# A change to a kernel

A Trainium2 kernel in Tile. Each change is traced through the code before it is run; then its result is given, and at the end why.

## The inputs

From the reference program:

~~~python
kernel_name = 'mk_seq_preln_d2_jaxref_r8_d3afc8'
~~~

The reference program's inputs, by name, type and shape:

~~~text
L0_attn_x: float32 [8, 512, 128]
L0_attn_wq: float32 [128, 16, 64]
L0_attn_bq: float32 [16, 64]
L0_attn_wk: float32 [128, 16, 64]
L0_attn_bk: float32 [16, 64]
L0_attn_wv: float32 [128, 16, 64]
L0_attn_bv: float32 [16, 64]
L0_attn_wo: float32 [16, 64, 128]
L0_attn_bo: float32 [128]
L0_ffn_w_gate: float32 [352, 128]
L0_ffn_w_up: float32 [352, 128]
L0_ffn_w_down: float32 [128, 352]
L1_attn_Wq: float32 [128, 16, 8]
L1_attn_Wk: float32 [128, 16, 8]
L1_attn_Wv: float32 [128, 16, 8]
L1_attn_Wout: float32 [16, 8, 128]
L1_ffn_norm_w: float32 [128]
L1_ffn_w1: float32 [512, 128]
L1_ffn_w3: float32 [512, 128]
L1_ffn_w2: float32 [128, 512]
L1_ffn_gate_w: float32 [8, 128]
L1_ffn_a1: float32 [8, 16, 128]
L1_ffn_b1: float32 [8, 512, 16]
L1_ffn_a3: float32 [8, 16, 128]
L1_ffn_b3: float32 [8, 512, 16]
L1_ffn_a2: float32 [8, 16, 512]
L1_ffn_b2: float32 [8, 128, 16]
~~~

## The kernel

This version passes the check below. Parts that the changes do not touch are left out, as marked.

~~~python
from contextlib import ExitStack
import concourse.bass as bass
import concourse.tile as tile
from concourse import mybir
from concourse._compat import with_exitstack
from concourse.bass import ts
from concourse.masks import make_identity
F32 = mybir.dt.float32
F32R = mybir.dt.float32r
BF16 = mybir.dt.bfloat16
U32 = mybir.dt.uint32
AF = mybir.ActivationFunctionType
ALU = mybir.AluOpType
AX = mybir.AxisListType
P = 128
NB = 8
S = 512
NT = S // P
D = 128
HD0 = 1024
NC0 = HD0 // P
FF = 352
FP = 384
NF0 = FP // P
H1 = 16
NG = 4
E = 8
R = 16
FM = 512
NFM = FM // P
VW = 10
NEG = -1.0e30
class View:
    def __init__(self, buf, shape, path=()):
        self.buf, self.shape, self.path = buf, tuple(shape), path
    def _new(self, shape, *step):
        return View(self.buf, shape, (*self.path, step))
    def __getitem__(self, key):
        keys = key if isinstance(key, tuple) else (key,)
        shape, at = [], 0
        for k in keys:
            n = self.shape[at]
            if isinstance(k, slice):
                shape.append(len(range(*k.indices(n))))
            elif not isinstance(k, int):
                shape.append(k.size)
            at += 1
        return self._new((*shape, *self.shape[at:]), "__getitem__", (key,), {})
    def rearrange(self, pattern, **sizes):
        left, right = pattern.split("->")
        asked, at = dict(sizes), 0
        for group in _groups(left):
            n, free = self.shape[at], []
            for name in group:
                if name in sizes:
                    n //= sizes[name]
                else:
                    free.append(name)
            for name in free:
                sizes[name] = n
            at += 1
        shape = []
        for group in _groups(right):
            n = 1
            for name in group:
                n *= sizes[name]
            shape.append(n)
        return self._new(shape, "rearrange", (pattern,), asked)
    def unsqueeze(self, d):
        return self._new((*self.shape[:d], 1, *self.shape[d:]), "unsqueeze", (d,), {})
    def to_broadcast(self, shape):
        return self._new(shape, "to_broadcast", (list(shape),), {})
    def bitcast(self, dtype):
        return self._new(self.shape, "bitcast", (dtype,), {})
    def real(self):
        v = self.buf.place
        for name, a, k in self.path:
            v = getattr(v, name)(*a, **k)
        return v
def _groups(side):
    out, inside = [], None
    for word in side.replace("(", " ( ").replace(")", " ) ").split():
        if word == "(":
            inside = []
        elif word == ")":
            out.append(inside)
            inside = None
        elif inside is None:
            out.append([word])
        else:
            inside.append(word)
    return out
class Buf:
    def __init__(self, tag=None, place=None):
        self.tag, self.place = tag, place
        self.writer, self.readers = None, []
        self.first, self.users = None, {}
class Step:
    def __init__(self, number, engine, lane):
        self.number, self.engine, self.rank, self.lane = number, engine, 0.0, lane
        self.calls, self.needs, self.takes, self.uses = [], {}, [], {}
        self.cost, self.slow = 0.0, 0.0
        self.start = self.end = None
class Plan:
    HOP = {"tensor": 0.25, "vector": 0.12, "scalar": 0.12, "gpsimd": 0.15, "sync": 0.2}
    def __init__(self, nc):
        self.nc, self.steps, self.open = nc, [], None
        self.lane, self.tags = None, {}
        self.engines = {n: Engine(self, n) for n in (*self.HOP, "either")}
    def tag(self, name, places):
        self.tags[name] = list(places)
    def tile(self, tag, shape):
        buf = Buf(tag)
        place = self.tags[tag][0]
        v = View(buf, place.shape)
        whole = list(place.shape[1:])
        n, have = 1, 1
        for s in shape[1:]:
            n *= s
        for s in whole:
            have *= s
        if list(shape[1:]) != whole:
            if len(whole) > 1:
                names = " ".join(f"a{i}" for i in range(len(whole)))
                v = v.rearrange(f"p {names} -> p ({names})")
            if n != have:
                v = v[:, 0:n]
            if len(shape) > 2:
                names = [f"b{i}" for i in range(len(shape) - 1)]
                v = v.rearrange(
                    f"p ({' '.join(names)}) -> p {' '.join(names)}", **dict(zip(names, shape[1:]))
                )
        return v[0 : shape[0]] if shape[0] != P else v
    def fixed(self, place):
        return View(Buf(place=place), place.shape)
    def one_go(self):
        return OneGo(self)
    def together(self):
        return Together(self)
    def span(self, lane, low, high):
        return Span(self, lane, low, high)
    def add(self, engine, method, a, k):
        step = self.open
        if step is None:
            step = Step(len(self.steps), engine, self.lane)
            self.steps.append(step)
        elif step.engine is None:
            step.engine = engine
        assert step.engine == engine
        out = [k["out"]] if "out" in k else [a[0]]
        ins = [x for x in (*a[0 if "out" in k else 1 :], *k.values()) if isinstance(x, View)]
        if k.get("accum_out") is not None:
            out.append(k["accum_out"])
        step.calls.append((method, a, k))
        fast = "vector" if engine == "either" else engine
        if method is not None:
            step.cost += cost(fast, method, out[0], ins, a, k)
        if engine == "either":
            step.slow += cost("gpsimd", method, out[0], ins, a, k)
        for v in ins:
            if all(v is not o for o in out) and isinstance(v, View):
                self.reads(step, v.buf)
        for v in out:
            if isinstance(v, View):
                self.writes(step, v.buf)
    def reads(self, step, buf):
        assert buf.writer is not None or buf.tag is None
        if buf.writer is not None and buf.writer is not step:
            step.needs[buf.writer] = True
        buf.readers.append(step)
        self.used(step, buf)
    def writes(self, step, buf):
        for s in (buf.writer, *buf.readers):
            if s is not None and s is not step:
                step.needs[s] = True
        buf.writer, buf.readers = step, []
        if buf.first is None and buf.tag is not None:
            buf.first = step
            step.takes.append(buf)
        self.used(step, buf)
    def used(self, step, buf):
        buf.users[step] = True
        step.uses[buf] = True
    def ordered(self):
# ... lines 185 to 197 left out
        for s in self.steps:
            if not left[s]:
                waiting[s.engine].append(s)
        turns = {}
        for s in sorted(self.steps, key=lambda s: (s.rank, s.number), reverse=True):
# ... lines 203 to 207 left out
        while done < len(self.steps):
            for e in self.HOP:
                while busy[e] <= now:
                    best, kept = None, set()
                    shared = waiting["either"] if e in ("vector", "gpsimd") else []
                    ready = [s for s in (*waiting[e], *shared) if ready_at[s] <= now]
                    for s in sorted(ready, key=lambda s: (s.rank, s.number)):
# ... lines 215 to 243 left out
                    for n in then[s]:
# ... lines 245 to 247 left out
                        if not left[n]:
                            waiting[n.engine].append(n)
            times = [t for t, _, _ in ends if t > now]
            times += [busy[e] for e in self.HOP if busy[e] > now]
# ... lines 252 to 267 left out
    def issue(self):
        for s in self.ordered():
            for b in s.takes:
                b.place = self.tags[b.tag][self.slots[b]]
            e = getattr(self.nc, s.engine)
            for method, a, k in s.calls:
                if method is None:
                    continue
                a = [x.real() if isinstance(x, View) else x for x in a]
                k = {n: x.real() if isinstance(x, View) else x for n, x in k.items()}
                getattr(e, method)(*a, **k)
class OneGo:
    def __init__(self, plan):
        self.plan = plan
    def __enter__(self):
        p = self.plan
        assert p.open is None
        p.open = Step(len(p.steps), None, p.lane)
        p.steps.append(p.open)
    def __exit__(self, *_):
        self.plan.open = None
class Together:
    def __init__(self, plan):
        self.plan = plan
    def __enter__(self):
        self.first = len(self.plan.steps)
    def __exit__(self, *_):
        some = self.plan.steps[self.first :]
        for s in some[1:]:
            for n in s.needs:
                if n not in some:
                    some[0].needs[n] = True
class Span:
    def __init__(self, plan, lane, low, high):
        self.plan, self.lane, self.low, self.high = plan, lane, low, high
    def __enter__(self):
        self.plan.lane = self.lane
        self.first = len(self.plan.steps)
    def __exit__(self, *_):
        steps = self.plan.steps[self.first :]
        total, done = sum(s.cost for s in steps) or 1.0, 0.0
        for s in steps:
            s.rank = self.low + (self.high - self.low) * done / total
            done += s.cost
class Nc:
    def __init__(self, plan):
        for name, engine in plan.engines.items():
            setattr(self, name, engine)
class Engine:
    def __init__(self, plan, name):
        self.plan, self.name = plan, name
    def __getattr__(self, method):
        return lambda *a, **k: self.plan.add(self.name, method, a, k)
def _free(v):
    n = 1
    for s in v.shape[1:]:
        n *= s
    return n
def cost(engine, method, out, ins, a, k):
    n = _free(out)
    wide = max([n] + [_free(v) for v in ins])
    if engine == "tensor":
        if method == "transpose":
            return 0.17
        lhs, rhs = (list(a) + [k.get("lhsT"), k.get("rhs")])[1:3]
        rows, cols, n = lhs.shape[0], _free(lhs), _free(rhs)
        if BF16 in (getattr(lhs, "dtype", None), getattr(rhs, "dtype", None)):
            return 0.08
        if rows < 64:
            return 0.12 + n * 0.25e-3
        if cols < 64:
            return 0.04 + n * 0.48e-3
        return 0.03 + n * 2.1e-3
    if engine == "vector":
        if method == "reciprocal":
            return 0.06 + n * 6.42e-3
        if method == "tensor_scalar":
            return 0.15 + n * 0.6e-3
        if method == "bn_stats":
            return 0.28
        return 0.15 + wide * 1.07e-3
    if engine == "scalar":
        at_each = [k.get(w) for w in ("bias", "scale")]
        return 0.16 + wide * 0.83e-3 + sum(
            t for v, t in zip(at_each, (0.1, 0.13)) if v is not None and not isinstance(v, float)
        )
    if engine == "gpsimd":
        if method == "affine_select":
            return 0.45
        if method == "memset":
            return 0.15
        if k.get("op") == ALU.pow or ALU.pow in a:
            return 1.15
        return 0.12 + n * 2.4e-3
    return 0.66
LANES = ("linear", "fp4", "attention", "experts")
SBUF = (
    ("x", [P, NT, D], 5, F32),
    *((f"st {lane}", [P, NT, 6], 1, F32) for lane in LANES),
    *((f"mv {lane}", [P, NT, 2], 2, F32) for lane in LANES),
    *((f"s4 {lane}", [P, NT], 12, F32) for lane in LANES),
    ("s1", [P, 1], 8, F32),
    ("xn", [P, NT, D], 1, F32),
    ("xnT", [P, S], 1, F32),
    ("ex", [P, S], 3, F32),
    ("kf", [P, S], 2, F32),
    ("qf", [P, S], 5, F32),
    ("v", [P, S], 2, F32),
    ("z", [P, S], 2, F32),
    ("wk_o", [P, D], 5, F32),
    ("xf", [P, NT, D], 2, F32),
    ("xfT", [P, S], 1, F32),
    ("half", [P, 512], 2, F32),
    ("sc", [P, 44], 4, F32),
    ("qa", [P, 704], 2, F32),
    ("h", [P, 2, FF], 2, F32),
    ("hq", [P, 2, FP], 2, F32),
    ("hqT", [P, NF0, P], 2, F32),
    ("xa", [P, NT, D], 1, F32),
    ("xr", [P, NT, D], 1, F32),
    ("xaT", [P, S], 1, F32),
    ("qk", [P, 2, S], 2, F32R),
    ("on", [P, NT, D], 1, F32),
    ("oT", [P, NT, P], 1, F32),
    ("mx", [P, NT, 4], 3, F32),
    ("m2", [P, NT, 4, 2], 2, F32R),
    ("mr", [8, S], 1, F32R),
    ("rz", [P, NT * 4], 2, F32),
    ("pr", [P, 2, S], 4, F32),
    ("tT", [P, S], 1, F32),
    ("pb", [P, NT, E], 1, F32),
    ("mk", [P, 2, S], 1, BF16),
    ("top", [P, 2, NT], 1, F32),
# ... lines 401 to 408 left out
def block_kernel(
    ctx: ExitStack,
    tc: tile.TileContext,
    x: bass.AP,
    wq: bass.AP,
# ... lines 414 to 438 left out
):
    dev = tc.nc
    plan = Plan(dev)
    PSUM = bass.MemoryType.PSUM
    const = ctx.enter_context(tc.tile_pool(name="const", bufs=1))
    sums = ctx.enter_context(tc.tile_pool(name="sums", bufs=1, space=PSUM))
    def places(name, shape, count, dtype=F32, pool=None):
        plan.tag(name, [
            (pool or const).tile(list(shape), dtype, name=f"{name}_{i}", tag=f"{name}_{i}")
            for i in range(count)
        ])
    places("pair", [P, 2, 512], 2, pool=sums)
    places("mid", [P, 512], 1, pool=sums)
    places("ahead", [P, 512], 3, pool=sums)
    for name, shape, count, dtype in SBUF:
        places(name, shape, count, dtype)
    def load(name, src, queue=dev.sync):
        t = const.tile(list(src.shape), F32, name=name, tag=name)
        queue.dma_start(t, src)
        return t
    def load_x(b):
        t = plan.tile("x", [P, NT, D])
        if b == 0:
            plan.add("sync", None, (t,), {})
        else:
            plan.engines["sync"].dma_start(t, x[b].rearrange("(t p) d -> p t d", p=P))
        return t
    dev.sync.dma_start(plan.tags["x"][0], x[0].rearrange("(t p) d -> p t d", p=P))
    bqkv_sb = load("bqkv_sb", bqkv)
    wk_sb = load("wk_sb", wk)
    wv_sb = load("wv_sb", wv)
    wq_sb = load("wq_sb", wq)
    wo_sb = load("wo_sb", wo.rearrange("(c p) o -> p c o", p=P), dev.scalar)
    bo_sb = load("bo_sb", bo.rearrange("(o i) -> o i", i=1), dev.scalar)
    wst = plan.tags["um"][0].rearrange("p a b s -> p (a b s)")[:, 0 : 3 * NF0 * D].rearrange(
        "p (i c d) -> p i c d", i=3, c=NF0
    )
    dev.gpsimd.memset(wst[:, 0:2, 2, :], 0.0)
    dev.gpsimd.memset(wst[:, 2, 2, :], 0.0)
    for i, w in enumerate((w_gate, w_up)):
        dev.sync.dma_start(wst[:, i, 0:2, :], w[0:256].rearrange("(c p) d -> p c d", p=P))
        dev.sync.dma_start(wst[0:96, i, 2, :], w[256:FF])
    dev.sync.dma_start(wst[:, 2].rearrange("p c d -> p (c d)")[:, 0:FF], w_down)
    wide = plan.tags["act"][0].rearrange("p i (h c) -> p i h c", c=32)
    for i, w in enumerate((aq, ak)):
        dev.sync.dma_start(wide[:, i], w.rearrange("d (h c) -> d h c", c=32))
    aqk_sb = const.tile([P, 2, H1, 8], F32, name="aqk_sb", tag="aqk_sb")
    dev.gpsimd.tensor_copy(aqk_sb, wide[:, :, :, 0:8])
    aq_sb, ak_sb = (aqk_sb[:, i].rearrange("p h c -> p (h c)") for i in range(2))
    av_sb = load("av_sb", av)
# ... lines 489 to 501 left out
    ident = const.tile([P, P], F32, name="ident", tag="ident")
    make_identity(dev, ident)
    ident16 = const.tile([P, P], BF16, name="ident16", tag="ident16")
    dev.vector.tensor_copy(ident16, ident)
    mask_q = const.tile([P, P], BF16, name="mask_q", tag="mask_q")
    dev.gpsimd.memset(mask_q, 0.0)
    dev.gpsimd.affine_select(
        out=mask_q, in_=mask_q, pattern=[[-1, P]], compare_op=ALU.is_ge,
        fill=NEG, base=0, channel_multiplier=1,
    )
    neghalf = const.tile([P, NT], F32, name="neghalf", tag="neghalf")
    dev.gpsimd.memset(neghalf, -0.5)
    rank = const.tile([P, NT, E], F32, name="rank", tag="rank")
    for e in range(E):
        dev.gpsimd.memset(rank[:, :, e : e + 1], float(E - e))
    bqk1_sb = const.tile([P, 2, NC0], F32, name="bqk1_sb", tag="bqk1_sb")
    dev.vector.tensor_scalar(bqk1_sb, bqkv_sb[:, 0:2, :], 1.0, None, ALU.add)
    eps_sb = const.tile([P, 1], F32, name="eps_sb", tag="eps_sb")
    dev.gpsimd.memset(eps_sb, 1e-6)
    vas = [const.tile([P, NT, H1, VW], F32, name=f"va{i}", tag=f"va{i}") for i in range(2)]
    for t in vas:
        dev.gpsimd.memset(t, 0.0)
        dev.gpsimd.memset(t[:, :, :, 8:9], 1.0)
    NKT = 4
    kTs = [const.tile([P, S], F32R, name=f"kT{i}", tag=f"kT{i}") for i in range(NKT)]
    qTs = [const.tile([P, S], F32R, name=f"qT{i}", tag=f"qT{i}") for i in range(NKT)]
    for t in kTs:
        dev.vector.tensor_scalar(t, wq_sb[:, 0:S], 0.0, 1.0, ALU.mult, ALU.add)
    wT = const.tile([P, 3, NF0, P], F32, name="wT", tag="wT")
    nc = Nc(plan)
    vas = [plan.fixed(t) for t in vas]
    kTs = [plan.fixed(t) for t in kTs]
    qTs = [plan.fixed(t) for t in qTs]
    wT = plan.fixed(wT)
    memory = ctx.enter_context(tc.tile_pool(name="memory", bufs=1, space=bass.MemoryType.DRAM))
    stacks = [
        plan.fixed(memory.tile([2, 4, P, S], F32, name=f"stacks{i}", tag=f"stacks{i}"))
        for i in range(2)
    ]
    wst = plan.fixed(wst)
    one_go, together, new = plan.one_go, plan.together, plan.tile
    xs = {}
    def rsqrt_plus(src, eps):
        t = new(f"s4 {plan.lane}", [P, NT])
        nc.vector.tensor_scalar(t, src, eps, None, ALU.add)
        o = new(f"s4 {plan.lane}", [P, NT])
        nc.gpsimd.tensor_tensor(o, t, neghalf, ALU.pow)
        return o
    def ln_stats(xt):
        st = new(f"st {plan.lane}", [P, NT, 6])
        mv = new(f"mv {plan.lane}", [P, NT, 2])
        for t in range(NT):
            nc.vector.bn_stats(st[:, t, :], xt[:, t, :])
        for t in range(NT):
            nc.vector.bn_aggr(mv[:, t, :], st[:, t, :])
        return mv, rsqrt_plus(mv[:, :, 1], 1e-5)
    def ln_apply(dst, xt, mv, rstd):
        off = new(f"s4 {plan.lane}", [P, NT])
        nc.vector.scalar_tensor_tensor(off, mv[:, :, 0], -1.0, rstd, ALU.mult, ALU.mult)
        for t in range(NT):
            nc.scalar.activation(
                dst[:, t, :], xt[:, t, :], AF.Identity,
                bias=off[:, t : t + 1], scale=rstd[:, t : t + 1],
            )
    def transposed(src, n, tag):
        pt = new(tag, [P, 512])
        with one_go():
            for t in range(n):
                nc.tensor.transpose(pt[:, ts(t, P)], src[:, t, :], ident)
        return pt[:, 0 : n * P]
    def normed_T(xt, tag, xn_tag, xnT_tag):
        xn = new(xn_tag, [P, NT, D])
        ln_apply(xn, xt, *ln_stats(xt))
        xnT = new(xnT_tag, [P, S])
        nc.scalar.copy(xnT, transposed(xn, NT, tag))
        return xnT
    def swish(dst, gate, up):
        half = new("half", [P, up.shape[1]])
        nc.scalar.activation(dst, gate, AF.Tanh, scale=0.5)
        nc.scalar.activation(half, up, AF.Copy, scale=0.5)
        nc.vector.scalar_tensor_tensor(dst, dst, 1.0, gate, ALU.add, ALU.mult)
        nc.either.tensor_tensor(dst, dst, half, ALU.mult)
    def linear_attention(b):
        xnT = normed_T(xs[b], "ahead", "xn", "xnT")
        def feature(c, i, w, tag, **accum):
            pw = new("ahead", [P, S])
            nc.tensor.matmul(pw, w[:, ts(c, P)], xnT, start=True, stop=True)
            ex, f = new("ex", [P, S]), new(tag, [P, S])
            nc.scalar.activation(ex, pw, AF.Exp, bias=bqkv_sb[:, i, c : c + 1])
            nc.scalar.activation(f, pw, AF.Identity, bias=bqk1_sb[:, i, c : c + 1])
            nc.vector.tensor_scalar(ex, ex, -1.0, 1.0, ALU.add, ALU.add)
            nc.vector.scalar_tensor_tensor(f, ex, 1.0, f, ALU.min, ALU.max, **accum)
            return f
        def products(c):
            ks, kv = new("s1", [P, 1]), new("s1", [P, 1])
            kf = feature(c, 1, wk_sb, "kf", accum_out=ks)
            pw = new("ahead", [P, S])
            nc.tensor.matmul(pw, wv_sb[:, ts(c, P)], xnT, start=True, stop=True)
            v = new("v", [P, S])
            nc.scalar.activation(v, pw, AF.Identity, bias=bqkv_sb[:, 2, c : c + 1])
            qf = feature(c, 0, wq_sb, "qf")
            z = new("z", [P, S])
            nc.scalar.activation(z, qf, AF.Identity, bias=eps_sb, scale=ks)
            nc.vector.scalar_tensor_tensor(v, v, 1.0, kf, ALU.mult, ALU.mult, accum_out=kv)
            for part in (slice(0, 256), slice(256, S)):
                nc.vector.reciprocal(z[:, part], z[:, part])
            nc.either.tensor_tensor(qf, qf, z, ALU.mult)
            wk_o = new("wk_o", [P, D])
            nc.scalar.activation(wk_o, wo_sb[:, c, :], AF.Copy, scale=kv)
            return wk_o, qf
        y = new("qf", [P, S])
        for half in range(2):
            pairs = [products(c) for c in range(4 * half, 4 * half + 4)]
            po = new("ahead", [P, S])
            with together():
                for i, (wk_o, qz) in enumerate(pairs):
                    nc.tensor.matmul(po, wk_o, qz, start=(i == 0), stop=(i == 3))
            if half == 0:
                nc.scalar.activation(y, po, AF.Identity, bias=bo_sb)
            else:
                nc.vector.tensor_tensor(y, po, y, ALU.add)
        g = new("z", [P, S])
        nc.scalar.activation(g, y, AF.Square)
        nc.vector.tensor_scalar(g, g, 0.044715, 1.0, ALU.mult, ALU.add)
        nc.either.tensor_tensor(g, g, y, ALU.mult)
        nc.scalar.activation(g, g, AF.Tanh, scale=0.7978845608028654)
        nc.vector.scalar_tensor_tensor(g, g, 1.0, y, ALU.add, ALU.mult)
        pt = transposed(g.rearrange("p (t d) -> p t d", t=NT), NT, "ahead")
        xf = xs[b].rearrange("p t d -> p (t d)")
        nc.vector.scalar_tensor_tensor(xf, pt, 0.5, xf, ALU.mult, ALU.add)
    def quantised(dst, src):
        rows = dst.shape[1]
        n = src.shape[1]
        nb = n // 16
# ... lines 636 to 639 left out
        m = new("qa", [P, n])
        nc.vector.tensor_reduce(sc, src3, AX.X, ALU.max, apply_absolute_value=True)
        nc.vector.tensor_scalar(sc, sc, 1.0 / 6.0, 1e-12, ALU.mult, ALU.max)
        nc.vector.reciprocal(rs, sc)
        nc.vector.tensor_scalar(rs, rs, 1.0 - 2.0 ** -24, None, ALU.mult)
        nc.either.tensor_tensor(
            a.rearrange("p (k i) -> p k i", i=16), src3,
            rs.unsqueeze(2).to_broadcast([P, nb, 16]), ALU.mult,
        )
        nc.vector.tensor_scalar(
# ... lines 650 to 661 left out
    def fp4_weights():
        for i in range(3):
            wqt = new("hq", [P, NF0, D])
            quantised(
                wqt.rearrange("p (w c) (k i) -> p w (c k) i", w=1, i=16),
                wst[:, i].rearrange("p c d -> p (c d)"),
            )
            nc.scalar.copy(
                wT[:, i].rearrange("p c m -> p (c m)"), transposed(wqt, NF0, "ahead")
            )
    def fp4_feed_forward(b):
# ... lines 673 to 680 left out
        for half in range(2):
            h = new("h", [P, 2, FF])
            for j in range(2):
                t = 2 * half + j
                pgu = [new("ahead", [P, FF]) for _ in range(2)]
                with one_go():
                    for i in range(2):
                        nc.tensor.matmul(
                            pgu[i], xqT[:, ts(t, P)],
                            wT[:, i].rearrange("p c m -> p (c m)")[:, 0:FF],
                            start=True, stop=True,
                        )
                swish(h[:, j, :], *pgu)
            hq = new("hq", [P, 2, FP])
            nc.gpsimd.memset(hq[:, :, FF:FP], 0.0)
            quantised(
                hq[:, :, 0:FF].rearrange("p t (k i) -> p t k i", i=16),
# ... lines 698 to 700 left out
            for j in range(2):
                hqT = new("hqT", [P, NF0, P])
                nc.scalar.copy(
                    hqT.rearrange("p c m -> p (c m)"),
                    transposed(
                        hq[:, j, :].rearrange("p (c m) -> p c m", c=NF0), NF0, "ahead"
                    ),
                )
                hqTs.append(hqT)
            pd = new("ahead", [P, 2, D])
            with together():
                for j in range(2):
                    for c in range(NF0):
                        nc.tensor.matmul(
                            pd[:, j, :], hqTs[j][:, c, :], wT[:, 2, c, :],
                            start=(c == 0), stop=(c == NF0 - 1),
                        )
            some = xs[b][:, 2 * half : 2 * half + 2, :]
            nc.vector.tensor_tensor(some, pd, some, ALU.add)
    def projected(b):
        xnT = normed_T(xs[b], "mid", "xa", "xaT")
        pqk = new("pair", [P, 2, S])
        nc.tensor.matmul(pqk[:, 0, :], aq_sb, xnT, start=True, stop=True)
        nc.tensor.matmul(pqk[:, 1, :], ak_sb, xnT, start=True, stop=True)
        upper, lower = new("qk", [P, 2, S]), new("qk", [P, 2, S])
        nc.scalar.copy(upper, pqk)
        nc.vector.tensor_tensor(lower, pqk, upper.bitcast(F32), ALU.subtract)
        pv = new("mid", [P, S])
        with one_go():
            for t in range(NT):
                nc.tensor.matmul(
                    pv[:, ts(t, P)], xnT[:, ts(t, P)], av_sb, start=True, stop=True
                )
        nc.scalar.copy(
            vas[b % 2].rearrange("p t h c -> p (t h) c")[:, :, 0:8],
            pv.rearrange("p (k c) -> p k c", c=8),
        )
        for c in range(4):
            with one_go():
                for which, half in enumerate((c // 2, c % 2)):
                    nc.sync.dma_start(
                        stacks[b % 2][which, c], (upper, lower)[half].bitcast(F32)[:, which, :]
                    )
    def duo(ts_, n, i):
        return ts_[(2 * n + i) % NKT]
    def duo(ts_, n, i):
        return ts_[(2 * n + i) % NKT]
    def spread(n):
        rows = 32 * (n % NG)
        for i in range(2):
            with one_go():
                for h in range(2):
                    mine = slice(rows + 16 * i + 8 * h, rows + 16 * i + 8 * h + 8)
                    for which, dst in enumerate((qTs, kTs)):
                        nc.sync.dma_start(
                            duo(dst, n, i).bitcast(F32)[64 * h : 64 * h + 32, :],
                            stacks[n // NG % 2][which, :, mine, :],
                        )
    def largest(n, t, i, mx):
        w = (t + 1) * P
        psc = new("pair", [P, 2, 512])
        with one_go():
            for h in range(2):
                rows = slice(64 * h, 64 * h + 32)
                nc.tensor.matmul(
                    psc[:, h, 0:w], duo(qTs, n, i)[rows, ts(t, P)], duo(kTs, n, i)[rows, 0:w],
                    start=True, stop=False,
                )
            for h in range(2):
                nc.tensor.matmul(psc[:, h, ts(t, P)], ident16, mask_q, start=False, stop=True)
        nc.vector.tensor_reduce(
            mx[:, t, 2 * i : 2 * i + 2], psc[:, :, 0:w], AX.X, ALU.max, negate=True
        )
    def to_queries(n, mx):
        m2 = new("m2", [P, NT, 4, 2])
        nc.vector.tensor_copy(m2[:, :, :, 0], mx)
        nc.vector.tensor_tensor(m2[:, :, :, 1], mx, m2.bitcast(F32)[:, :, :, 0], ALU.subtract)
        pt = new("mid", [P, S])
        with one_go():
            for t in range(NT):
                nc.tensor.transpose(
                    pt[0:8, ts(t, P)], m2.bitcast(F32)[:, t].rearrange("p j k -> p (j k)"), ident
                )
        mr = new("mr", [8, S])
        nc.scalar.copy(mr, pt[0:8, :])
        with one_go():
            for j in range(4):
                h = j % 2
                nc.sync.dma_start(
                    duo(qTs, n, j // 2).bitcast(F32)[64 * h + 32 : 64 * h + 34, :],
                    mr.bitcast(F32)[2 * j : 2 * j + 2, :],
                )
    def scores(n, t, i):
        w = S - t * P
        psc = new("pair", [P, 2, 512])
        with one_go():
            for h in range(2):
                rows = slice(64 * h, 64 * h + 34)
                nc.tensor.matmul(
                    psc[:, h, 0:w], duo(kTs, n, i)[rows, ts(t, P)],
                    duo(qTs, n, i)[rows, t * P : S], start=True, stop=True,
                )
        pr = new("pr", [P, 2, S])
        nc.scalar.activation(pr[:, :, 0:w], psc[:, :, 0:w], AF.Exp, scale=8.0 ** -0.5)
        nc.gpsimd.affine_select(
            out=pr[:, :, 0:P], in_=pr[:, :, 0:P], pattern=[[0, 2], [1, P]],
            compare_op=ALU.is_ge, fill=0.0, base=0, channel_multiplier=-1,
        )
        return pr
    def group(n, on):
        b, g = n // NG, n % NG
        more = n + 1 < NG * NB
        if more:
            begin(n + 1)
            mx = new("mx", [P, NT, 4])
        po = new("mid", [P, S])
        for t in range(NT):
            prs = []
            for i in range(2):
                if more:
                    largest(n + 1, t, i, mx)
                prs.append(scores(n, t, i))
            with one_go():
                for j in range(4):
                    nc.tensor.matmul(
                        po[32 * j : 32 * j + VW, t * P : S], vas[b % 2][:, t, 4 * g + j, :],
                        prs[j // 2][:, j % 2, 0 : S - t * P],
                        start=(t == 0), stop=(t == NT - 1),
                    )
        if more:
            to_queries(n + 1, mx)
        oT = new("oT", [P, NT, P])
        nc.scalar.copy(oT.rearrange("p t q -> p (t q)"), po)
        pt = transposed(oT, NT, "mid").rearrange("p (k c) -> p k c", c=32)
        rz = new("rz", [P, NT * 4])
        nc.vector.reciprocal(rz, pt[:, :, 8])
        nc.vector.tensor_tensor(
            on.rearrange("p t (h c) -> p t h c", c=8)[:, :, 4 * g : 4 * g + 4, :],
            pt.rearrange("p (t j) c -> p t j c", t=NT)[:, :, :, 0:8],
            rz.rearrange("p (t j) -> p t j", t=NT).unsqueeze(3).to_broadcast([P, NT, 4, 8]),
            ALU.mult,
        )
    def to_model(b, on):
        onT = new("oT", [P, NT, P]).rearrange("p t q -> p (t q)")
        nc.scalar.copy(onT, transposed(on, NT, "mid"))
        pa = new("mid", [P, NT, D])
        with one_go():
            for t in range(NT):
                nc.tensor.matmul(
                    pa[:, t, :], onT[:, ts(t, P)], aout_sb, start=True, stop=True
                )
        nc.vector.tensor_tensor(xs[b], pa, xs[b], ALU.add)
    def begin(n):
        if n % NG == 0:
            projected(n // NG)
        spread(n)
    def causal_attention(b):
        on = new("on", [P, NT, D])
        for n in range(NG * b, NG * b + NG):
            group(n, on)
        to_model(b, on)
    def first_maxima():
        begin(0)
        mx = new("mx", [P, NT, 4])
        for t in range(NT):
            for i in range(2):
                largest(0, t, i, mx)
        to_queries(0, mx)
    given = {}
    def routed(b):
        mv, rstd = ln_stats(xs[b])
        ms = new(f"s4 {plan.lane}", [P, NT])
        nc.vector.tensor_tensor(ms, rstd, rstd, ALU.mult)
        nc.vector.tensor_tensor(ms, ms, mv[:, :, 1], ALU.mult)
        rr = rsqrt_plus(ms, 1e-6)
        nc.vector.tensor_tensor(rr, rr, rstd, ALU.mult)
        nx = new("xr", [P, NT, D])
        ln_apply(nx, xs[b], mv, rr)
        tT = new("tT", [P, S])
        nc.scalar.activation(tT, transposed(nx, NT, "ahead"), AF.Copy, scale=nw_sb)
        pg = new("ahead", [P, NT, E])
        with one_go():
            for t in range(NT):
                nc.tensor.matmul(pg[:, t, :], tT[:, ts(t, P)], gw_sb, start=True, stop=True)
        def per_expert(v):
            return v.unsqueeze(2).to_broadcast([P, NT, E])
        def reduced(src, op):
            o = new(f"s4 {plan.lane}", [P, NT])
            nc.vector.tensor_reduce(o, src, AX.X, op)
            return o
        pb = new("pb", [P, NT, E])
        nc.vector.tensor_tensor(pb, pg, per_expert(reduced(pg, ALU.max)), ALU.subtract)
        nc.scalar.activation(pb, pb, AF.Exp)
        gs = reduced(pb, ALU.add)
        nc.vector.reciprocal(gs, gs)
        nc.vector.tensor_tensor(pb, pb, per_expert(gs), ALU.mult)
        mk = new("mk", [P, 2, S])
        top = new("top", [P, 2, NT])
        for k in range(2):
            nc.vector.tensor_reduce(top[:, k, :], pb, AX.X, ALU.max)
            oh = new("oh", [P, NT, E])
            nc.vector.tensor_tensor(oh, pb, per_expert(top[:, k, :]), ALU.is_equal)
            nc.vector.tensor_tensor(oh, oh, rank, ALU.mult)
            nc.vector.tensor_tensor(oh, oh, per_expert(reduced(oh, ALU.max)), ALU.is_equal)
            if k == 0:
                nc.vector.scalar_tensor_tensor(pb, oh, -2.0, pb, ALU.mult, ALU.add)
# ... lines 907 to 971 left out
        for half in range(2):
# ... lines 973 to 1016 left out
    def heads(w):
        z = np.zeros((D, H1, 32), w.dtype)
        z[:, :, :8] = w
        return z.reshape(D, H1 * 32)
    bias = np.stack([v[f"L0_attn_b{c}"].reshape(NC0, P).T for c in "qkv"], axis=1)
# ... lines 1022 to 1051 left out
def kernel(**inputs):
# ... lines 1053 to 1057 left out
    for i, a in enumerate(_laid_out(inputs)):
        a = np.ascontiguousarray(a)
        arrays[f"in_{i}"] = a
        args.append(
            nc.dram_tensor(f"in_{i}", a.shape, mybir.dt.from_np(a.dtype), kind="ExternalInput").ap()
        )
    args.append(nc.dram_tensor("out_0", (NB, S, D), F32, kind="ExternalOutput").ap())
# ... lines 1065 to 1068 left out
~~~

## The check

Each version is built for the chip and then run in the instruction-level simulator with its race detector on. The run must end, and the outputs must be finite and agree with the reference within bounds. A version can fail by a data race, a semaphore race, a deadlock, NaN or inf, wrong values, a read of memory that it has not written, or a refusal by the build. The simulator fills memory that was never written with NaN and refuses most reads of bytes that still belong to an earlier tile. Tile gives a tile its slot at its first write; tiles of one tag take their slots in the order in which the code first writes them, while other ready work may be reordered; a deadlock over slots is found when the kernel is built.

## Change 1, to the kernel above

~~~diff
--- before.py
+++ after.py
@@ -102,7 +102,7 @@
         self.cost, self.slow = 0.0, 0.0
         self.start = self.end = None
 class Plan:
-    HOP = {"tensor": 0.25, "vector": 0.12, "scalar": 0.12, "gpsimd": 0.15, "sync": 0.2}
+    HOP = {"tensor": 0.1, "vector": 0.1, "scalar": 0.1, "gpsimd": 0.1, "sync": 0.2}
     def __init__(self, nc):
         self.nc, self.steps, self.open = nc, [], None
         self.lane, self.tags = None, {}
@@ -318,6 +318,7 @@
         self.plan, self.name = plan, name
     def __getattr__(self, method):
         return lambda *a, **k: self.plan.add(self.name, method, a, k)
+DENSE = 1.1
 def _free(v):
     n = 1
     for s in v.shape[1:]:
@@ -328,52 +329,57 @@
     wide = max([n] + [_free(v) for v in ins])
     if engine == "tensor":
         if method == "transpose":
-            return 0.17
+            return 0.12
         lhs, rhs = (list(a) + [k.get("lhsT"), k.get("rhs")])[1:3]
         rows, cols, n = lhs.shape[0], _free(lhs), _free(rhs)
         if BF16 in (getattr(lhs, "dtype", None), getattr(rhs, "dtype", None)):
             return 0.08
-        if rows < 64:
-            return 0.12 + n * 0.25e-3
+        if rows == 32:
+            return 0.055 + n * 0.125e-3
+        if rows <= 64:
+            return 0.09 + n * 0.25e-3
+        if n < 16:
+            return 0.2
         if cols < 64:
-            return 0.04 + n * 0.48e-3
-        return 0.03 + n * 2.1e-3
+            return 0.035 + n * 0.42e-3
+        return DENSE * (0.04 + n * 1.66e-3)
     if engine == "vector":
         if method == "reciprocal":
-            return 0.06 + n * 6.42e-3
+            return 0.06 + n * 6.3e-3
         if method == "tensor_scalar":
-            return 0.15 + n * 0.6e-3
+            return 0.14 + n * 0.57e-3
         if method == "bn_stats":
-            return 0.28
-        return 0.15 + wide * 1.07e-3
+            return 0.21
+        return 0.12 + wide * 1.05e-3
     if engine == "scalar":
         at_each = [k.get(w) for w in ("bias", "scale")]
-        return 0.16 + wide * 0.83e-3 + sum(
-            t for v, t in zip(at_each, (0.1, 0.13)) if v is not None and not isinstance(v, float)
+        return 0.13 + wide * 0.79e-3 + sum(
+            t for v, t in zip(at_each, (0.05, 0.1)) if v is not None and not isinstance(v, float)
         )
     if engine == "gpsimd":
         if method == "affine_select":
-            return 0.45
+            return 0.42
         if method == "memset":
-            return 0.15
+            return 0.12
         if k.get("op") == ALU.pow or ALU.pow in a:
             return 1.15
-        return 0.12 + n * 2.4e-3
-    return 0.66
+        return 0.1 + n * 2.3e-3
+    return 0.62
 LANES = ("linear", "fp4", "attention", "experts")
 SBUF = (
     ("x", [P, NT, D], 5, F32),
     *((f"st {lane}", [P, NT, 6], 1, F32) for lane in LANES),
     *((f"mv {lane}", [P, NT, 2], 2, F32) for lane in LANES),
-    *((f"s4 {lane}", [P, NT], 12, F32) for lane in LANES),
+    *((f"s4 {lane}", [P, NT], 10, F32) for lane in LANES),
     ("s1", [P, 1], 8, F32),
     ("xn", [P, NT, D], 1, F32),
     ("xnT", [P, S], 1, F32),
-    ("ex", [P, S], 3, F32),
+    ("ex", [P, S], 2, F32),
     ("kf", [P, S], 2, F32),
     ("qf", [P, S], 5, F32),
     ("v", [P, S], 2, F32),
-    ("z", [P, S], 2, F32),
+    ("z", [P, S], 3, F32),
+    ("r", [P, S], 1, F32),
     ("wk_o", [P, D], 5, F32),
     ("xf", [P, NT, D], 2, F32),
     ("xfT", [P, S], 1, F32),
@@ -389,9 +395,9 @@
     ("qk", [P, 2, S], 2, F32R),
     ("on", [P, NT, D], 1, F32),
     ("oT", [P, NT, P], 1, F32),
-    ("mx", [P, NT, 4], 3, F32),
-    ("m2", [P, NT, 4, 2], 2, F32R),
-    ("mr", [8, S], 1, F32R),
+    ("mx", [P, 4, NT], 2, F32),
+    ("m2", [P, 4, 2, NT], 2, F32R),
+    ("mr", [32, P], 2, F32R),
     ("rz", [P, NT * 4], 2, F32),
     ("pr", [P, 2, S], 4, F32),
     ("tT", [P, S], 1, F32),
@@ -450,6 +456,7 @@
     places("pair", [P, 2, 512], 2, pool=sums)
     places("mid", [P, 512], 1, pool=sums)
     places("ahead", [P, 512], 3, pool=sums)
+    dev.vector.memset(plan.tags["mid"][0], 0.0)
     for name, shape, count, dtype in SBUF:
         places(name, shape, count, dtype)
     def load(name, src, queue=dev.sync):
@@ -514,8 +521,6 @@
     rank = const.tile([P, NT, E], F32, name="rank", tag="rank")
     for e in range(E):
         dev.gpsimd.memset(rank[:, :, e : e + 1], float(E - e))
-    bqk1_sb = const.tile([P, 2, NC0], F32, name="bqk1_sb", tag="bqk1_sb")
-    dev.vector.tensor_scalar(bqk1_sb, bqkv_sb[:, 0:2, :], 1.0, None, ALU.add)
     eps_sb = const.tile([P, 1], F32, name="eps_sb", tag="eps_sb")
     dev.gpsimd.memset(eps_sb, 1e-6)
     vas = [const.tile([P, NT, H1, VW], F32, name=f"va{i}", tag=f"va{i}") for i in range(2)]
@@ -525,8 +530,9 @@
     NKT = 4
     kTs = [const.tile([P, S], F32R, name=f"kT{i}", tag=f"kT{i}") for i in range(NKT)]
     qTs = [const.tile([P, S], F32R, name=f"qT{i}", tag=f"qT{i}") for i in range(NKT)]
-    for t in kTs:
-        dev.vector.tensor_scalar(t, wq_sb[:, 0:S], 0.0, 1.0, ALU.mult, ALU.add)
+    for some, value in ((kTs, 1.0), (qTs[1::2], 0.0)):
+        for t in some:
+            dev.vector.tensor_scalar(t, wq_sb[:, 0:S], 0.0, value, ALU.mult, ALU.add)
     wT = const.tile([P, 3, NF0, P], F32, name="wT", tag="wT")
     nc = Nc(plan)
     vas = [plan.fixed(t) for t in vas]
@@ -583,35 +589,44 @@
         nc.either.tensor_tensor(dst, dst, half, ALU.mult)
     def linear_attention(b):
         xnT = normed_T(xs[b], "ahead", "xn", "xnT")
-        def feature(c, i, w, tag, **accum):
+        def elu(c, i, w, tag, **accum):
             pw = new("ahead", [P, S])
             nc.tensor.matmul(pw, w[:, ts(c, P)], xnT, start=True, stop=True)
             ex, f = new("ex", [P, S]), new(tag, [P, S])
             nc.scalar.activation(ex, pw, AF.Exp, bias=bqkv_sb[:, i, c : c + 1])
-            nc.scalar.activation(f, pw, AF.Identity, bias=bqk1_sb[:, i, c : c + 1])
-            nc.vector.tensor_scalar(ex, ex, -1.0, 1.0, ALU.add, ALU.add)
-            nc.vector.scalar_tensor_tensor(f, ex, 1.0, f, ALU.min, ALU.max, **accum)
+            nc.scalar.activation(f, pw, AF.Relu, bias=bqkv_sb[:, i, c : c + 1])
+            nc.vector.scalar_tensor_tensor(f, ex, -1.0, f, ALU.add, ALU.min, **accum)
             return f
-        def products(c):
+        def features(c):
             ks, kv = new("s1", [P, 1]), new("s1", [P, 1])
-            kf = feature(c, 1, wk_sb, "kf", accum_out=ks)
+            kf = elu(c, 1, wk_sb, "kf", accum_out=ks)
+            nc.vector.tensor_scalar(ks, ks, float(S), None, ALU.add)
             pw = new("ahead", [P, S])
             nc.tensor.matmul(pw, wv_sb[:, ts(c, P)], xnT, start=True, stop=True)
             v = new("v", [P, S])
             nc.scalar.activation(v, pw, AF.Identity, bias=bqkv_sb[:, 2, c : c + 1])
-            qf = feature(c, 0, wq_sb, "qf")
+            nc.vector.scalar_tensor_tensor(v, kf, 1.0, v, ALU.add, ALU.mult, accum_out=kv)
+            qf = elu(c, 0, wq_sb, "qf")
+            nc.vector.tensor_scalar(qf, qf, 1.0, None, ALU.add)
             z = new("z", [P, S])
             nc.scalar.activation(z, qf, AF.Identity, bias=eps_sb, scale=ks)
-            nc.vector.scalar_tensor_tensor(v, v, 1.0, kf, ALU.mult, ALU.mult, accum_out=kv)
-            for part in (slice(0, 256), slice(256, S)):
-                nc.vector.reciprocal(z[:, part], z[:, part])
-            nc.either.tensor_tensor(qf, qf, z, ALU.mult)
             wk_o = new("wk_o", [P, D])
             nc.scalar.activation(wk_o, wo_sb[:, c, :], AF.Copy, scale=kv)
-            return wk_o, qf
+            return qf, z, wk_o
+        def products(c):
+            (q0, z0, w0), (q1, z1, w1) = features(c), features(c + 1)
+            r = new("r", [P, S])
+            nc.either.tensor_tensor(r, z0, z1, ALU.mult)
+            nc.either.tensor_tensor(q0, q0, z1, ALU.mult)
+            nc.either.tensor_tensor(q1, q1, z0, ALU.mult)
+            for part in (slice(0, 256), slice(256, S)):
+                nc.vector.reciprocal(r[:, part], r[:, part])
+            nc.either.tensor_tensor(q0, q0, r, ALU.mult)
+            nc.either.tensor_tensor(q1, q1, r, ALU.mult)
+            return [(w0, q0), (w1, q1)]
         y = new("qf", [P, S])
         for half in range(2):
-            pairs = [products(c) for c in range(4 * half, 4 * half + 4)]
+            pairs = [*products(4 * half), *products(4 * half + 2)]
             po = new("ahead", [P, S])
             with together():
                 for i, (wk_o, qz) in enumerate(pairs):
@@ -718,14 +733,14 @@
             some = xs[b][:, 2 * half : 2 * half + 2, :]
             nc.vector.tensor_tensor(some, pd, some, ALU.add)
     def projected(b):
-        xnT = normed_T(xs[b], "mid", "xa", "xaT")
+        xnT = normed_T(xs[b], "ahead", "xa", "xaT")
         pqk = new("pair", [P, 2, S])
         nc.tensor.matmul(pqk[:, 0, :], aq_sb, xnT, start=True, stop=True)
         nc.tensor.matmul(pqk[:, 1, :], ak_sb, xnT, start=True, stop=True)
         upper, lower = new("qk", [P, 2, S]), new("qk", [P, 2, S])
         nc.scalar.copy(upper, pqk)
         nc.vector.tensor_tensor(lower, pqk, upper.bitcast(F32), ALU.subtract)
-        pv = new("mid", [P, S])
+        pv = new("ahead", [P, S])
         with one_go():
             for t in range(NT):
                 nc.tensor.matmul(
@@ -743,8 +758,8 @@
                     )
     def duo(ts_, n, i):
         return ts_[(2 * n + i) % NKT]
-    def duo(ts_, n, i):
-        return ts_[(2 * n + i) % NKT]
+    def stack(i, h):
+        return slice(64 * h + 32 * i, 64 * h + 32 * i + 32)
     def spread(n):
         rows = 32 * (n % NG)
         for i in range(2):
@@ -753,49 +768,53 @@
                     mine = slice(rows + 16 * i + 8 * h, rows + 16 * i + 8 * h + 8)
                     for which, dst in enumerate((qTs, kTs)):
                         nc.sync.dma_start(
-                            duo(dst, n, i).bitcast(F32)[64 * h : 64 * h + 32, :],
+                            duo(dst, n, i).bitcast(F32)[stack(i, h), :],
                             stacks[n // NG % 2][which, :, mine, :],
                         )
-    def largest(n, t, i, mx):
+    def largest(n, t, mx):
         w = (t + 1) * P
-        psc = new("pair", [P, 2, 512])
+        pscs = [new("pair", [P, 2, 512]) for _ in range(2)]
         with one_go():
-            for h in range(2):
-                rows = slice(64 * h, 64 * h + 32)
-                nc.tensor.matmul(
-                    psc[:, h, 0:w], duo(qTs, n, i)[rows, ts(t, P)], duo(kTs, n, i)[rows, 0:w],
-                    start=True, stop=False,
-                )
-            for h in range(2):
-                nc.tensor.matmul(psc[:, h, ts(t, P)], ident16, mask_q, start=False, stop=True)
-        nc.vector.tensor_reduce(
-            mx[:, t, 2 * i : 2 * i + 2], psc[:, :, 0:w], AX.X, ALU.max, negate=True
+            for i, psc in enumerate(pscs):
+                for h in range(2):
+                    rows = stack(i, h)
+                    nc.tensor.matmul(
+                        psc[:, h, 0:w], duo(qTs, n, i)[rows, ts(t, P)],
+                        duo(kTs, n, i)[rows, 0:w], start=True, stop=False,
+                    )
+            for psc in pscs:
+                for h in range(2):
+                    nc.tensor.matmul(
+                        psc[:, h, ts(t, P)], ident16, mask_q, start=False, stop=True
+                    )
+        for i, psc in enumerate(pscs):
+            nc.vector.tensor_reduce(
+                mx[:, 2 * i : 2 * i + 2, t], psc[:, :, 0:w], AX.X, ALU.max, negate=True
+            )
+    def to_queries(n, mx):
+        m2 = new("m2", [P, 4, 2, NT])
+        nc.vector.tensor_copy(m2[:, :, 0, :], mx)
+        nc.vector.tensor_tensor(m2[:, :, 1, :], mx, m2.bitcast(F32)[:, :, 0, :], ALU.subtract)
+        pt = new("ahead", [P, S])
+        nc.tensor.transpose(
+            pt[0:32, 0:P], m2.bitcast(F32).rearrange("p j k t -> p (j k t)"), ident
         )
-    def to_queries(n, mx):
-        m2 = new("m2", [P, NT, 4, 2])
-        nc.vector.tensor_copy(m2[:, :, :, 0], mx)
-        nc.vector.tensor_tensor(m2[:, :, :, 1], mx, m2.bitcast(F32)[:, :, :, 0], ALU.subtract)
-        pt = new("mid", [P, S])
-        with one_go():
-            for t in range(NT):
-                nc.tensor.transpose(
-                    pt[0:8, ts(t, P)], m2.bitcast(F32)[:, t].rearrange("p j k -> p (j k)"), ident
-                )
-        mr = new("mr", [8, S])
-        nc.scalar.copy(mr, pt[0:8, :])
+        mr = new("mr", [32, P])
+        nc.scalar.copy(mr, pt[0:32, 0:P])
         with one_go():
             for j in range(4):
-                h = j % 2
+                i, h = j // 2, j % 2
+                row = 64 * h + 32 * (1 - i)
                 nc.sync.dma_start(
-                    duo(qTs, n, j // 2).bitcast(F32)[64 * h + 32 : 64 * h + 34, :],
-                    mr.bitcast(F32)[2 * j : 2 * j + 2, :],
+                    duo(qTs, n, i).bitcast(F32)[row : row + 2, :],
+                    mr.bitcast(F32)[8 * j : 8 * j + 8, :],
                 )
     def scores(n, t, i):
         w = S - t * P
         psc = new("pair", [P, 2, 512])
         with one_go():
             for h in range(2):
-                rows = slice(64 * h, 64 * h + 34)
+                rows = slice(64 * h, 64 * h + (64 if i else 34))
                 nc.tensor.matmul(
                     psc[:, h, 0:w], duo(kTs, n, i)[rows, ts(t, P)],
                     duo(qTs, n, i)[rows, t * P : S], start=True, stop=True,
@@ -812,14 +831,12 @@
         more = n + 1 < NG * NB
         if more:
             begin(n + 1)
-            mx = new("mx", [P, NT, 4])
+            mx = new("mx", [P, 4, NT])
         po = new("mid", [P, S])
         for t in range(NT):
-            prs = []
-            for i in range(2):
-                if more:
-                    largest(n + 1, t, i, mx)
-                prs.append(scores(n, t, i))
+            if more:
+                largest(n + 1, t, mx)
+            prs = [scores(n, t, i) for i in range(2)]
             with one_go():
                 for j in range(4):
                     nc.tensor.matmul(
@@ -831,7 +848,7 @@
             to_queries(n + 1, mx)
         oT = new("oT", [P, NT, P])
         nc.scalar.copy(oT.rearrange("p t q -> p (t q)"), po)
-        pt = transposed(oT, NT, "mid").rearrange("p (k c) -> p k c", c=32)
+        pt = transposed(oT, NT, "ahead").rearrange("p (k c) -> p k c", c=32)
         rz = new("rz", [P, NT * 4])
         nc.vector.reciprocal(rz, pt[:, :, 8])
         nc.vector.tensor_tensor(
@@ -842,8 +859,8 @@
         )
     def to_model(b, on):
         onT = new("oT", [P, NT, P]).rearrange("p t q -> p (t q)")
-        nc.scalar.copy(onT, transposed(on, NT, "mid"))
-        pa = new("mid", [P, NT, D])
+        nc.scalar.copy(onT, transposed(on, NT, "ahead"))
+        pa = new("ahead", [P, NT, D])
         with one_go():
             for t in range(NT):
                 nc.tensor.matmul(
@@ -861,10 +878,9 @@
         to_model(b, on)
     def first_maxima():
         begin(0)
-        mx = new("mx", [P, NT, 4])
+        mx = new("mx", [P, 4, NT])
         for t in range(NT):
-            for i in range(2):
-                largest(0, t, i, mx)
+            largest(0, t, mx)
         to_queries(0, mx)
     given = {}
     def routed(b):
~~~

### Trace

1. Hunks in order.
 - `HOP` and `cost`, plus new `DENSE`: planner timing.
 - `SBUF` table: `s4` 12 to 10, `ex` 3 to 2, `z` 2 to 3, new `r`; `mx` becomes [P,4,NT] x2, `m2` [P,4,2,NT], `mr` [32,P] x2.
 - A `memset` of PSUM tag `mid`; `bqk1_sb` removed; odd `qTs` filled with 0.0.
 - `linear_attention`: elu through Relu, and one reciprocal per pair of chunks `c`.
 - `projected`, `to_queries`, the `oT` transpose and `to_model` move from `mid` to `ahead`.
 - `stack(i, h)`: rows 64h+32i. `spread`, `largest`, `to_queries` and `scores` change rows and shapes.

2. Planner hunk. `HOP` keeps its five keys. `cost` reads only shapes, and every branch returns a number. Order moves, but `reads` and `writes` still build `needs` from each Buf, and Tile adds its own dependencies on the real tiles. `ordered` is partly left out, so its slot logic is not judged here.

3. Feature map. Before: max(min(exp,1), x+1). Now `f` = relu(x), then `(f, ex, -1.0, f, ALU.add, ALU.min)` gives min(exp(x)-1, relu(x)). At x=2: min(6.39, 2)=2. At x=-1: min(-0.632, 0)=-0.632. That is elu, without the +1. If exp is large, min selects f.

4. Where does the +1 return? `ks` is the sum of elu over 512 columns, then `ks + float(S)` adds 512. `v` becomes `(kf + 1.0) * v`, summed into `kv`. `qf` gets `+1.0` before `z`. All three uses are covered. The former op1 was `max` with the same sum in `accum_out`, so the accumulator is not tied to op1. The cancellation error near 6e-8 matters only for qf about that small or smaller; that needs x near -17 or below.

5. Paired reciprocal. r = z0*z1, q0 = q0*z1, q1 = q1*z0, then r = 1/r, giving q0/z0 and q1/z1. Both reads of z0 and z1 precede nothing that rewrites them. z is near 512 times a few, so the product is about 1e6, and at the smallest 1e-12: finite either way. The slices `r[:, part]` are distinct Views for input and output; `reads` adds the step itself and `writes` skips `s is not step`. No self-dependency arises.

6. Slots in linear. `z`: two live per pair, three places. `ex`: released by the `scalar_tensor_tensor`. `qf`: half 0 holds four and then `y` is first written, making five; half 1 holds four more beside `y`, again five once the first four are released by `po`. The constant is 5. `wk_o` has at most four needed per half, out of 5. `s1`: two per c, four per pair, of 8. `r`: one, with pairs queued behind its last reader. All close.

7. `mid`. Who writes the rows that `nc.scalar.copy(oT..., po)` reads? The matmuls write rows 32j to 32j+9 only. The former full writers (transposes, `pv`, `pa`) have moved to `ahead`. Rows 10 to 31 of each quadrant are now written by `dev.vector.memset(plan.tags["mid"][0], 0.0)`, before any plan step and in fp32, which VectorE may write to PSUM. With t=0 `start=True` covers columns 0 to 511, so later t accumulate on set bits. The memset closes the suspicion.

8. `ahead` has three banks and now serves attention too. Does attention hold one bank while wanting another? `transposed`, `pv`, `pa` and the one transpose in `to_queries` each take one bank and drain into SBUF. The `oT` transpose waits for `on` (one place), which `to_model` of the previous batch frees after one more `ahead`. `oT` having one place lets one such holder stand, so two banks remain. fp4's `pgu` takes two in one step. The experts' use is left out in part. No cycle shows in the printed lines.

9. `pair`: two places of two banks. `largest` now takes both in one step. The step with two takes of one tag already exists in `pgu`. Holders release through a reduce into `mx` or an Exp into `pr`. `mx` has two places: mx(n+1) is written while mx(n) drains through `to_queries(n)`, which needs `m2` and `ahead`, not `pair`. `pr` has four, two per t. `pqk` waits on `qk`, freed by DMAs to `stacks`. Those wait on spreads of two batches earlier, well behind in rank. No wait cycle follows.

10. PSUM banks in `largest`. Row tiles: i=0 at rows 0 and 64, i=1 at 32 and 96, K=32. Four outputs go to four banks, (psc0,h0), (psc0,h1), (psc1,h0), (psc1,h1). The Trainium skill's TensorE page forbids nothing here: operand starts at 0/32/64/96 are the tile rows, so 96 is allowed, and between two matmuls the PSUM page's collision concerns different row tiles of one tiling mode in one bank and quadrant. The K=128 mask matmuls then add on bits each bank's `start=True` set, over columns ts(t,P), within 0:w, for t=0 (0:128) through t=3 (384:512).

11. Rows in `scores`. Tile index (2n+i)%4 has parity i, so odd tiles always serve i=1. i=0: data at 64h..64h+31, maxima at row 64h+32*(1-0), 34 rows read. i=1: data at 64h+32..64h+63, maxima at 64h and 64h+1, 64 rows read. Rows 64h+2..64h+31 of odd qT: who writes them? `(qTs[1::2], 0.0)`. The kT counterparts hold 1.0 and `spread` never touches them there. The contribution is 30 x 0 x 1 = 0. Even qT rows above 64h+33 are unread. Closed for n=0, middle and n=31.

12. Maxima layout. `mx[:, 2i:2i+2, t]` puts j=2i+h first. m2 flattens to j*8 + k*4 + t, 32 columns; transposing [128,32] gives [32,128], and `pt[0:32, 0:P]` matches `mr`. Source rows 8j..8j+7, in order (k,t), go to `[row : row+2, :]`, i.e. k by 512 with column t*128+q. Flat order agrees: row 4k+t, column q is flat k*512 + t*128 + q.

13. Is a DMA of [8,128] into [2,512] legal? Counts are 1024 each. `spread` already sends [4,8,512] into [32,512], so unequal shapes of equal size are accepted there, though with DRAM on one side. If the builder split the source as (2,4,128), dim 1 would step partitions, which the skill's DMA page says mis-addresses. The printed view is [8,128] with dim 0 alone stepping partitions, and by the DMA page's rule for how many engines run, k=2 divides 8 and 2, four rows to one. No printed line makes the split; this stays a residual risk.

14. Space. `ex` -2 KiB, `z` +2, `r` +2, `mr` 2 KiB to 1 KiB; `mx`, `s4`, `bqk1_sb` shrink. Growth is under 1 KiB; the total has left-out rows. `bqk1_sb` has no remaining printed reader. `s4` at 10 exceeds the live count visible in `routed`.

15. Weighing. Arithmetic, rows, initial writes and banks all close on printed lines. The riskiest new access is the [8,128] to [2,512] SBUF copy, closed by the equal flat order and one partition step in dim 0. Next comes the wider read of odd qT, closed by the 0.0 fill. The forecast is a pass, with residual doubt on the builder's handling of that copy and of row 96.

Verdict before the run: it passes the check (chance of passing: 73 in 100).

### Result

The version passed the check.

## Why change 1 passed

A near version read memory that it had not written, or went out of bounds:

~~~text
RuntimeError: Attempt to read data for psum tensor mid_0_63 (id: 3) accessed memory that's partially uninitialized
~~~

From that version to this one:

~~~diff
--- before.py
+++ after.py
@@ -457,4 +457,5 @@
     places("mid", [P, 512], 1, pool=sums)
     places("ahead", [P, 512], 3, pool=sums)
+    dev.vector.memset(plan.tags["mid"][0], 0.0)
     for name, shape, count, dtype in SBUF:
         places(name, shape, count, dtype)
~~~

The change moves every writer that filled all of `mid` out to `ahead`: the transposes, `pv` and `pa`. Only `po` is left in the printed lines, and with `VW` = 10 its four matmuls for each `t` write rows `32 * j` to `32 * j + 9`. Yet `nc.scalar.copy(oT.rearrange("p t q -> p (t q)"), po)` reads all 128 rows, so 22 rows of each 32-row quadrant need another writer. That writer is `dev.vector.memset(plan.tags["mid"][0], 0.0)`, issued before any planned step.

The near version lacks just that line and stopped with `psum tensor mid_0_63` "partially uninitialized", which fits a read of those rows. The message names the tensor but no reader; the copy into `oT` is the only reader of `mid` in the printed lines. The rule is the check's: no read of unwritten memory. In the earlier passing kernel `projected` wrote full transposes and `pv` into `mid` before the first `po`.

On the other paths, the rows beside the moved maxima, 64h+2 to 64h+31 of the odd tiles, are covered by the 0.0 fill of `qTs[1::2]` and the 1.0 in `kTs`, which give 30 zero products per half.

The trace in hindsight. The forecast was right. Step 7 decided it and named the line the near version lacks; step 15 nonetheless ranked the `mr` copy as the riskiest access.

Step 2, "`cost` reads only shapes", is false: it also reads `getattr(lhs, "dtype", None)`, `method`, `k.get("op")` and `bias`/`scale`. Step 8, "The `oT` transpose waits for `on`", is false: the transpose needs `oT` and an `ahead` bank; the later multiply, `nc.vector.tensor_tensor`, waits for `on`. Its "`oT` having one place lets one such holder stand" fails with it: the transpose is the last reader of `oT`, so that place is free again while the multiply still holds its `ahead` bank. Step 6 overcounts `qf` in half 0: `y` is first written from `po`, after the four matmuls that last read the four `qf`, so those four are no longer needed beside it; the peak of five is in half 1.

The pass settles for the checker the [8,128] to [2,512] copy of step 13, row 96, and slots. Steps 2, 8 and 14 leaned on left-out lines (`ordered`, experts, `routed`). Behaviour on a chip was not run.

To carry over. When a change moves users off a shared PSUM tag, list which rows the remaining writers cover and compare them with the widest read; rows of that read that only the departed users wrote need an initial write, or the read has to leave them out.
